# Attention phase with half-row score slots: ordering of the running row minimum on the Vector engine, reviewed with the slot schedule and PSUM hand-offs around it

A Trainium2 kernel in raw Bass, reviewed for correctness before it was run.

## The reference

~~~python
import numpy as np
import jax
import jax.numpy as jnp
def _softmax(x, axis=-1):
    return jax.nn.softmax(x, axis=axis)
def _gelu(x):
    return jax.nn.gelu(x, approximate=True)
def _silu(x):
    return jax.nn.silu(x)
def _sigmoid(x):
    return jax.nn.sigmoid(x)
def _layernorm(x, axis=-1, eps=1e-05):
    m = jnp.mean(x, axis=axis, keepdims=True)
    v = jnp.var(x, axis=axis, keepdims=True)
    return (x - m) / jnp.sqrt(v + eps)
def _scatter_add(tgt, idx, src, axis=0):
    return tgt.at[idx].add(src)
def _segment_sum(src, seg, n):
    return jax.ops.segment_sum(src, seg, n)
kernel_name = 'mk_decoder_preln_d1_seqx_r2_47ac77'
def setup_inputs(seed: int=0):
    np.random.seed(seed)
    _w = jnp.asarray
    def _rec_inputs():
        import jax
        import jax.numpy as jnp
        _rk = jax.random.key(seed)
        x = -0.0002928 + 1 * jax.random.normal(jax.random.fold_in(_rk, 1), (16, 224, 512), jnp.float32)
        _lenS = 224 - jax.random.randint(jax.random.fold_in(_rk, 7), (16,), 0, max(1, 224 // 4) + 1, jnp.int32)
        _lenS2 = 750 - jax.random.randint(jax.random.fold_in(_rk, 8), (16,), 0, max(1, 750 // 4) + 1, jnp.int32)
        _ctx_1024P = jax.random.normal(jax.random.fold_in(_rk, 11), (16, 16, 512), jnp.float32)
        _ctx_1024c = jax.random.dirichlet(jax.random.fold_in(_rk, 511), 0.3 * jnp.ones((16,), jnp.float32), (16, 750))
        _ctx_1024t = jnp.einsum('bsk,bkd->bsd', _ctx_1024c, _ctx_1024P)
        _ctx_1024t = _ctx_1024t * jax.lax.rsqrt(jnp.mean(jnp.square(_ctx_1024t)) + 1e-12) * 0.953939
        ctx_1024 = 0.000376506 + 0.999991 * (_ctx_1024t + 0.3 * jax.random.normal(jax.random.fold_in(_rk, 611), (16, 750, 512), jnp.float32))
        _validS = jnp.arange(224)[None, :] < _lenS[:, None]
        _validS2 = jnp.arange(750)[None, :] < _lenS2[:, None]
        _causal = jnp.tril(jnp.ones((224, 224), dtype=bool))
        mask_1x1xSxS2_fk1 = jnp.where(jnp.broadcast_to(_validS2[0:1, None, None, :], (1, 1, 224, 750)), 1.0, 0.0).astype(jnp.float32)
        return (x, ctx_1024, mask_1x1xSxS2_fk1)
    x, ctx_1024, mask_1x1xSxS2_fk1 = _rec_inputs()
    def _L0_attn_setup():
        import jax, jax.numpy as jnp
        import numpy as np
        D_MODEL, D_INNER, D_STATE, D_CONV, DT_RANK = (512, 1024, 16, 4, 64)
        EPS = 1e-05
        def _rmsnorm(x, w):
            x = x.astype(jnp.float32)
            return x * jax.lax.rsqrt(jnp.mean(x * x, axis=-1, keepdims=True) + EPS) * w
        def _mamba_block(residual, norm_w, W_in, conv_w, conv_b, W_x, W_dt, b_dt, A_log, D, W_out):
            B, L, _ = residual.shape
            hidden = _rmsnorm(residual, norm_w)
            residual = residual.astype(jnp.float32)
            xz = hidden @ W_in
            x, z = jnp.split(xz, 2, axis=-1)
            xc = jax.lax.conv_general_dilated(x.transpose(0, 2, 1), conv_w[:, None, :], (1,), [(D_CONV - 1, 0)], dimension_numbers=('NCH', 'OIH', 'NCH'), feature_group_count=D_INNER)
            x = jax.nn.silu((xc + conv_b[None, :, None]).transpose(0, 2, 1))
            x_dbl = x @ W_x
            dt = jax.nn.softplus(x_dbl[..., :DT_RANK] @ W_dt + b_dt)
            Bm = x_dbl[..., DT_RANK:DT_RANK + D_STATE]
            Cm = x_dbl[..., DT_RANK + D_STATE:]
            A = -jnp.exp(A_log)
            def step(h, inp):
                x_t, dt_t, B_t, C_t = inp
                dA = jnp.exp(dt_t[..., None] * A)
                h = dA * h + (dt_t * x_t)[..., None] * B_t[:, None, :]
                y = jnp.einsum('bdn,bn->bd', h, C_t)
                return (h, y)
            h0 = jnp.zeros((B, D_INNER, D_STATE), jnp.float32)
            xs = (x.transpose(1, 0, 2), dt.transpose(1, 0, 2), Bm.transpose(1, 0, 2), Cm.transpose(1, 0, 2))
            _, ys = jax.lax.scan(step, h0, xs)
            y = ys.transpose(1, 0, 2) + x * D
            y = y * jax.nn.silu(z)
            out = y @ W_out
            return residual + out
        key = jax.random.key(seed)
        ks = jax.random.split(key, 10)
        s = 0.02
        residual = jax.random.normal(ks[0], (2, 1024, D_MODEL), dtype=jnp.float32)
        norm_w = jnp.ones((D_MODEL,), jnp.float32)
        W_in = jax.random.normal(ks[1], (D_MODEL, 2 * D_INNER), jnp.float32) * s
        conv_w = jax.random.normal(ks[2], (D_INNER, D_CONV), jnp.float32) * s
        conv_b = jnp.zeros((D_INNER,), jnp.float32)
        W_x = jax.random.normal(ks[3], (D_INNER, DT_RANK + 2 * D_STATE), jnp.float32) * s
        W_dt = jax.random.normal(ks[4], (DT_RANK, D_INNER), jnp.float32) * s
        b_dt = jax.random.uniform(ks[5], (D_INNER,), jnp.float32, -4.0, -2.0)
        A_log = jnp.log(jnp.broadcast_to(jnp.arange(1, D_STATE + 1, dtype=jnp.float32), (D_INNER, D_STATE)))
        D = jnp.ones((D_INNER,), jnp.float32)
        W_out = jax.random.normal(ks[6], (D_INNER, D_MODEL), jnp.float32) * s
        return dict(residual=residual, norm_w=norm_w, W_in=W_in, conv_w=conv_w, conv_b=conv_b, W_x=W_x, W_dt=W_dt, b_dt=b_dt, A_log=A_log, D=D, W_out=W_out)
    _L0_attn_all = _L0_attn_setup()
    _L0_attn_in = {k: v for k, v in _L0_attn_all.items() if k in ('norm_w', 'W_in', 'conv_w', 'conv_b', 'W_x', 'W_dt', 'b_dt', 'A_log', 'D', 'W_out')}
    del _L0_attn_all
    def _L0_xattn_setup():
        import jax, jax.numpy as jnp
        import numpy as np
        D_MODEL = 512
        NUM_HEADS = 16
        DEPTH = D_MODEL // NUM_HEADS
        NEG_INF_SCALE = -1000000000.0
        def _split_heads(x):
            B, S, _ = x.shape
            return x.reshape(B, S, NUM_HEADS, DEPTH).transpose(0, 2, 1, 3)
        key = jax.random.key(seed)
        ks = jax.random.split(key, 12)
        B, S = (2, 1024)
        q = jax.random.normal(ks[0], (B, S, D_MODEL), dtype=jnp.float32)
        k = jax.random.normal(ks[1], (B, S, D_MODEL), dtype=jnp.float32)
        v = jax.random.normal(ks[2], (B, S, D_MODEL), dtype=jnp.float32)
        mask = jnp.triu(jnp.ones((S, S), dtype=jnp.float32), k=1)[None, None]
        scale = 1.0 / np.sqrt(D_MODEL)
        Wq = jax.random.normal(ks[3], (D_MODEL, D_MODEL), dtype=jnp.float32) * scale
        bq = jnp.zeros((D_MODEL,), dtype=jnp.float32)
        Wk = jax.random.normal(ks[4], (D_MODEL, D_MODEL), dtype=jnp.float32) * scale
        bk = jnp.zeros((D_MODEL,), dtype=jnp.float32)
        Wv = jax.random.normal(ks[5], (D_MODEL, D_MODEL), dtype=jnp.float32) * scale
        bv = jnp.zeros((D_MODEL,), dtype=jnp.float32)
        Wo = jax.random.normal(ks[6], (D_MODEL, D_MODEL), dtype=jnp.float32) * scale
        bo = jnp.zeros((D_MODEL,), dtype=jnp.float32)
        return {'v': v, 'k': k, 'q': q, 'mask': mask, 'Wq': Wq, 'bq': bq, 'Wk': Wk, 'bk': bk, 'Wv': Wv, 'bv': bv, 'Wo': Wo, 'bo': bo}
    _L0_xattn_all = _L0_xattn_setup()
    _L0_xattn_in = {k: v for k, v in _L0_xattn_all.items() if k in ('Wq', 'bq', 'Wk', 'bk', 'Wv', 'bv', 'Wo', 'bo')}
    del _L0_xattn_all
    def _L0_ffn_setup():
        import jax, jax.numpy as jnp
        import numpy as np
        def _binarize(w):
            alpha = jax.lax.stop_gradient(jnp.mean(jnp.abs(w), axis=1, keepdims=True))
            bw = alpha * jnp.sign(w)
            return w + jax.lax.stop_gradient(bw - w)
        key = jax.random.key(seed)
        k1, k2, k3, k4, k5 = jax.random.split(key, 5)
        D, H = (512, 2048)
        x = jax.random.normal(k1, (64, 196, D), dtype=jnp.float32)
        w1 = jax.random.normal(k2, (H, D), dtype=jnp.float32) * 0.02
        b1 = jax.random.normal(k3, (H,), dtype=jnp.float32) * 0.02
        w2 = jax.random.normal(k4, (D, H), dtype=jnp.float32) * 0.02
        b2 = jax.random.normal(k5, (D,), dtype=jnp.float32) * 0.02
        return {'x': x, 'w1': w1, 'b1': b1, 'w2': w2, 'b2': b2}
    _L0_ffn_all = _L0_ffn_setup()
    _L0_ffn_in = {k: v for k, v in _L0_ffn_all.items() if k in ('w1', 'b1', 'w2', 'b2')}
    del _L0_ffn_all
    return {'x': x, 'ctx_1024': ctx_1024, 'mask_1x1xSxS2_fk1': mask_1x1xSxS2_fk1, 'L0_attn_norm_w': _L0_attn_in['norm_w'], 'L0_attn_W_in': _L0_attn_in['W_in'], 'L0_attn_conv_w': _L0_attn_in['conv_w'], 'L0_attn_conv_b': _L0_attn_in['conv_b'], 'L0_attn_W_x': _L0_attn_in['W_x'], 'L0_attn_W_dt': _L0_attn_in['W_dt'], 'L0_attn_b_dt': _L0_attn_in['b_dt'], 'L0_attn_A_log': _L0_attn_in['A_log'], 'L0_attn_D': _L0_attn_in['D'], 'L0_attn_W_out': _L0_attn_in['W_out'], 'L0_xattn_Wq': _L0_xattn_in['Wq'], 'L0_xattn_bq': _L0_xattn_in['bq'], 'L0_xattn_Wk': _L0_xattn_in['Wk'], 'L0_xattn_bk': _L0_xattn_in['bk'], 'L0_xattn_Wv': _L0_xattn_in['Wv'], 'L0_xattn_bv': _L0_xattn_in['bv'], 'L0_xattn_Wo': _L0_xattn_in['Wo'], 'L0_xattn_bo': _L0_xattn_in['bo'], 'L0_ffn_w1': _L0_ffn_in['w1'], 'L0_ffn_b1': _L0_ffn_in['b1'], 'L0_ffn_w2': _L0_ffn_in['w2'], 'L0_ffn_b2': _L0_ffn_in['b2']}
def reference(x, ctx_1024, mask_1x1xSxS2_fk1, L0_attn_norm_w, L0_attn_W_in, L0_attn_conv_w, L0_attn_conv_b, L0_attn_W_x, L0_attn_W_dt, L0_attn_b_dt, L0_attn_A_log, L0_attn_D, L0_attn_W_out, L0_xattn_Wq, L0_xattn_bq, L0_xattn_Wk, L0_xattn_bk, L0_xattn_Wv, L0_xattn_bv, L0_xattn_Wo, L0_xattn_bo, L0_ffn_w1, L0_ffn_b1, L0_ffn_w2, L0_ffn_b2):
    import jax
    import jax.numpy as jnp
    def _L0_attn_ref(residual, norm_w, W_in, conv_w, conv_b, W_x, W_dt, b_dt, A_log, D, W_out):
        import jax, jax.numpy as jnp
        import numpy as np
        D_MODEL, D_INNER, D_STATE, D_CONV, DT_RANK = (512, 1024, 16, 4, 64)
        EPS = 1e-05
        def _rmsnorm(x, w):
            x = x.astype(jnp.float32)
            return x * jax.lax.rsqrt(jnp.mean(x * x, axis=-1, keepdims=True) + EPS) * w
        def _mamba_block(residual, norm_w, W_in, conv_w, conv_b, W_x, W_dt, b_dt, A_log, D, W_out):
            B, L, _ = residual.shape
            hidden = _rmsnorm(residual, norm_w)
            residual = residual.astype(jnp.float32)
            xz = hidden @ W_in
            x, z = jnp.split(xz, 2, axis=-1)
            xc = jax.lax.conv_general_dilated(x.transpose(0, 2, 1), conv_w[:, None, :], (1,), [(D_CONV - 1, 0)], dimension_numbers=('NCH', 'OIH', 'NCH'), feature_group_count=D_INNER)
            x = jax.nn.silu((xc + conv_b[None, :, None]).transpose(0, 2, 1))
            x_dbl = x @ W_x
            dt = jax.nn.softplus(x_dbl[..., :DT_RANK] @ W_dt + b_dt)
            Bm = x_dbl[..., DT_RANK:DT_RANK + D_STATE]
            Cm = x_dbl[..., DT_RANK + D_STATE:]
            A = -jnp.exp(A_log)
            def step(h, inp):
                x_t, dt_t, B_t, C_t = inp
                dA = jnp.exp(dt_t[..., None] * A)
                h = dA * h + (dt_t * x_t)[..., None] * B_t[:, None, :]
                y = jnp.einsum('bdn,bn->bd', h, C_t)
                return (h, y)
            h0 = jnp.zeros((B, D_INNER, D_STATE), jnp.float32)
            xs = (x.transpose(1, 0, 2), dt.transpose(1, 0, 2), Bm.transpose(1, 0, 2), Cm.transpose(1, 0, 2))
            _, ys = jax.lax.scan(step, h0, xs)
            y = ys.transpose(1, 0, 2) + x * D
            y = y * jax.nn.silu(z)
            out = y @ W_out
            return residual + out
        return _mamba_block(residual, norm_w, W_in, conv_w, conv_b, W_x, W_dt, b_dt, A_log, D, W_out)
    def _L0_xattn_ref(v, k, q, mask, Wq, bq, Wk, bk, Wv, bv, Wo, bo):
        import jax, jax.numpy as jnp
        import numpy as np
        D_MODEL = 512
        NUM_HEADS = 16
        DEPTH = D_MODEL // NUM_HEADS
        NEG_INF_SCALE = -1000000000.0
        def _split_heads(x):
            B, S, _ = x.shape
            return x.reshape(B, S, NUM_HEADS, DEPTH).transpose(0, 2, 1, 3)
        B, Sq, _ = q.shape
        qh = _split_heads(q @ Wq + bq)
        kh = _split_heads(k @ Wk + bk)
        vh = _split_heads(v @ Wv + bv)
        logits = jnp.einsum('bhqd,bhkd->bhqk', qh, kh) / jnp.sqrt(jnp.asarray(DEPTH, dtype=jnp.float32))
        logits = logits + mask * NEG_INF_SCALE
        attn = jax.nn.softmax(logits, axis=-1)
        out = jnp.einsum('bhqk,bhkd->bhqd', attn, vh)
        out = out.transpose(0, 2, 1, 3).reshape(B, Sq, D_MODEL)
        return out @ Wo + bo
    def _L0_ffn_ref(x, w1, b1, w2, b2):
        import jax, jax.numpy as jnp
        import numpy as np
        def _binarize(w):
            alpha = jax.lax.stop_gradient(jnp.mean(jnp.abs(w), axis=1, keepdims=True))
            bw = alpha * jnp.sign(w)
            return w + jax.lax.stop_gradient(bw - w)
        bw1 = _binarize(w1)
        h = jnp.einsum('bsd,hd->bsh', x, bw1) + b1
        h = jax.nn.gelu(h, approximate=False)
        bw2 = _binarize(w2)
        out = jnp.einsum('bsh,dh->bsd', h, bw2) + b2
        return out
    x = x + _L0_attn_ref(_layernorm(x, axis=-1), L0_attn_norm_w, L0_attn_W_in, L0_attn_conv_w, L0_attn_conv_b, L0_attn_W_x, L0_attn_W_dt, L0_attn_b_dt, L0_attn_A_log, L0_attn_D, L0_attn_W_out)
    x = x + _L0_xattn_ref(ctx_1024, ctx_1024, _layernorm(x, axis=-1), mask_1x1xSxS2_fk1, L0_xattn_Wq, L0_xattn_bq, L0_xattn_Wk, L0_xattn_bk, L0_xattn_Wv, L0_xattn_bv, L0_xattn_Wo, L0_xattn_bo)
    x = x + _L0_ffn_ref(_layernorm(x, axis=-1), L0_ffn_w1, L0_ffn_b1, L0_ffn_w2, L0_ffn_b2)
    return x
_drawn_inputs = setup_inputs
def setup_inputs(seed=0):
    import zlib
    import numpy as np
    out = dict(_drawn_inputs(seed))
    spreads = {'L0_attn_norm_w': (1.0, 0.6),
     'L0_attn_conv_b': (0.0, 0.8),
     'L0_attn_D': (1.0, 0.6),
     'L0_xattn_bq': (0.0, 2.0),
     'L0_xattn_bk': (0.0, 2.0),
     'L0_xattn_bv': (0.0, 2.0),
     'L0_xattn_bo': (0.0, 2.0)}
    factors = {'L0_attn_W_in': 8.0,
     'L0_attn_conv_w': 8.0,
     'L0_attn_W_x': 8.0,
     'L0_attn_W_dt': 8.0,
     'L0_attn_b_dt': 8.0,
     'L0_attn_A_log': 8.0,
     'L0_attn_W_out': 8.0,
     'L0_ffn_b1': 200.0,
     'L0_ffn_b2': 200.0,
     'ctx_1024': 8.0,
     'L0_xattn_Wq': 8.0,
     'L0_xattn_Wk': 8.0,
     'L0_xattn_Wv': 8.0,
     'L0_xattn_Wo': 8.0,
     'L0_ffn_w1': 64.0,
     'L0_ffn_w2': 58.293}
    for name, (base, spread) in spreads.items():
        noise = np.random.default_rng([zlib.crc32(name.encode()), seed]).standard_normal(out[name].shape)
        drawn = base * np.exp(spread * noise) if base else spread * noise
        out[name] = jnp.asarray(drawn.astype(out[name].dtype))
    for name, factor in factors.items():
        out[name] = (out[name] * factor).astype(out[name].dtype)
    return out
~~~

## The kernel before

This version failed with a data race:

~~~text
RaceCondition: Single-core race (core 0)
WRITE(b_half_min) without proper synchronization with prior op READ(b_half_min) which is DVE instruction #1684, but this WRITE is only synchronized with DVE instructions through #1683.
Prior Instruction I-32126 : DVE TensorTensor wait:S[b_ttr]>=8 out=[dt.float32@b_nmax_set:[[8, 112], [1, 4]]] in=[dt.float32@b_half_min_set:[[8, 112], [1, 4]], dt.float32@b_half_min_set+4:[[8, 112], [1, 4]]] op=AluOpType.min  update:S[b_nmax]++1
Current Instruction I-32128 : DVE TENSOR_TENSOR_REDUCE_ADD_MIN wait:S[b_s_ps]>=3 out=[dt.float32@b_sc1_set:[[3000, 112], [1, 375]], dt.float32@b_half_min_set:[[8, 112], [1, 1]]] in=[dt.float32@b_sps_set:[[2048, 112], [1, 375]], dt.float32@b_mask_set+750:[[1500, 112], [1, 375]], 300000000000000000000000000000000000000, -1] isa_opcode=174 verify=True op_name=TENSOR_TENSOR_REDUCE_ADD_MIN rd1_en=True subdim=0 shape=CustomDveShape.TTSS imm2=0.0 row=1 perf_max=0 stateful=False 
~~~

Parts that the change does not touch are left out, as marked.

~~~python
from contextlib import ExitStack
import numpy as np
import concourse.bass as bass
from concourse import mybir
P = 128
F32 = mybir.dt.float32
F32R = mybir.dt.float32r
ALU = mybir.AluOpType
ACT = mybir.ActivationFunctionType
AX_X = mybir.AxisListType.X
BANK = 512
EPS = 1e-5
NEG_INF_SCALE = -1e9
LOG1P_SMALL = 2.0 ** -8
class Memory:
    def __init__(self, nc, stack, prefix):
        self.nc, self.stack, self.prefix = nc, stack, prefix
    def sbuf(self, name, shape, dtype=F32):
        return self.stack.enter_context(self.nc.sbuf_tensor(self.prefix + name, shape, dtype))
    def arena(self, name, shape):
        self.sbuf(name, shape)
        return self.nc.sbuf_base - int(np.prod(shape[1:])) * 4
    def inside(self, name, shape, start, dtype=F32):
        return self.nc.alloc_sbuf_tensor_at(self.prefix + name, shape, dtype, offset=start)
    def psum(self, name, shape):
        return self.stack.enter_context(self.nc.psum_tensor(self.prefix + name, shape, F32))
    def semaphores(self, *names):
        self.signals = {n: self.nc.alloc_semaphore(self.prefix + n) for n in names}
# ... lines 29 to 64 left out
def mamba_phase(nc, t, x1_dram, bc_dram, du_dram, v_dram, mv1, wsum, shared):
    B, L, D = t["x"].shape
    TT = L // 2
    KD = D // P
    DI = t["W_out"].shape[0]
    M = DI // P
    R = t["W_dt"].shape[0]
    N = bc_dram.shape[1] // 2
    G4 = 4
    DG = P // G4
    Q = N // G4
    TAPS = t["conv_w"].shape[1]
    DA = 2
    RING = 8
    REPS = 3
    PAIRS = M // 2
    SLOTS = G4 * M
    ROW = L + 1
    CHUNK = Q * ROW
    BANKS = 3
    ZS = 3
    XS = 4
    EARLY = 6
    AHEAD = 5
    WINS = len(shared.w_in)
    KC = 125
    CHUNKS = t["ctxT"].shape[2] // KC
    V_SLOTS = (1, 5, 10, 12, 26, 30)
    assert TT <= P and 2 * L <= BANK and R + 2 * N <= P and CHUNK <= 2 * BANK and R == 64 and DG == 32
    pe, act, dve, pool, sp = nc.tensor, nc.scalar, nc.vector, nc.gpsimd, nc.sync
    with ExitStack() as stack:
# ... lines 96 to 136 left out
        S = mem.semaphores(
# ... lines 138 to 149 left out
        ALL = B * SLOTS
# ... lines 151 to 163 left out
        def tensor_program():
# ... lines 165 to 183 left out
            def transpose_h(b):
                pe.wait_ge(S["h"], 2 * (b + 1))
                for half in range(2):
                    bank = take_bank(("hT", b, half), "hT", 2 * b + half + 1)
                    for k in range(2 * half, 2 * half + 2):
                        for i in range(2):
                            col = (k % 2) * L + i * TT
# ... lines 191 to 260 left out
        def scalar_program():
# ... lines 262 to 291 left out
            def keep_hT(b):
                if b:
                    act.wait_ge(S["z_ps"], PAIRS * b)
                for half in range(2):
                    act.wait_ge(S["hT_ps"], 2 * b + half + 1)
                    for j in range(2):
                        k = 2 * half + j
                        e = act.activation(hT[:, k, :], work[:, bank_of["hT", b, half], j * L:(j + 1) * L],
                                           ACT.Copy, scale=norm_w[:, k:k + 1])
                    e.then_inc(S["hT"], 1)
# ... lines 302 to 325 left out
            def silus_x(b):
                act.wait_ge(S["conv"], PAIRS * (b + 1))
                if b:
                    act.wait_ge(S["du_out"], 16 * b)
                for half in halves:
                    act.activation(xs[:, half, :], conv[:, half, :], ACT.Silu).then_inc(S["xs"], 1)
                act.preload_act_table_set("natural_log_exp_and_others")
            def silus_z(b):
                act.wait_ge(S["z"], PAIRS * (b + 1))
                for half in halves:
                    act.activation(zs[b % ZS][:, half, :], zs[b % ZS][:, half, :], ACT.Silu).then_inc(S["zs"], 1)
                act.preload_act_table_set("natural_log_exp_and_others")
            def keep_xd(b):
# ... lines 339 to 358 left out
            def softplus_log(b, pair):
# ... lines 360 to 364 left out
                act.activation(conv[:, cols, :], conv[:, cols, :], ACT.Relu, bias=log_small[:]).then_inc(S["log_part"], 1)
            def skip(b, half):
                if b >= 2:
                    act.wait_ge(S["o_ps"], 2 * (b - 1))
                for m in range(half * M // 2, (half + 1) * M // 2):
                    e = act.activation(yT[b % 2][:, m, :], xs[:, m, :], ACT.Copy, scale=d_skip[:, m:m + 1])
                e.then_inc(S["skip"], 1)
# ... lines 372 to 715 left out
def attention_phase(nc, t, x1_dram, x2_dram, v_dram, mv_dram, mv1, mv2, shared):
    B, D, KEYS = t["ctxT"].shape
    L = x1_dram.shape[1]
    TT = L // 2
    KD = D // P
    HEADS = 16
    DH = D // HEADS
    GROUP = P // DH
    GROUPS = HEADS // GROUP
    SLOTS = HEADS
    KC = 125
    CHUNKS = KEYS // KC
    HALF = KEYS // 2
    HPAD = HALF + HALF % 2
    KPAD = 2 * HPAD
    PAIRS = CHUNKS // 2
    RAWS = 4
    SCALE = float(DH) ** -0.5
    N_ALL = B * SLOTS
    assert KC * CHUNKS == KEYS and CHUNKS % 2 == 0 and 2 * L <= BANK and HPAD <= BANK
    pe, act, dve, pool, sp = nc.tensor, nc.scalar, nc.vector, nc.gpsimd, nc.sync
    with ExitStack() as stack:
# ... lines 738 to 759 left out
        half_min = mem.sbuf("half_min", [TT, 2, GROUP])
        nmax = mem.sbuf("nmax", [TT, 2, GROUP])
        esum = mem.sbuf("esum", [TT, 2, HEADS])
        rsum = mem.sbuf("rsum", [TT, 2, GROUP])
# ... lines 764 to 770 left out
        S = mem.semaphores(
            "weights", "wq_in", "rows", "mask_in", "wo_in", "w1_in", *(f"raw{i}" for i in range(RAWS)),
            "xin0", "xin1", "xout0", "xout1", "pads", "row_var", "row_log", "row_guess", "rstd",
            "ln", "res", "unit", "hT", "ctx_hi", "ctx_lo", "k32", "q32", "v0", "v1", "bv", "bo",
            "s_ps", "bq", "mask", "ttr", "nmax", "exp", "t_ps", "pt_act", "pt_dve",
            "rwide", "rb", "pv", "oT", "x2", "x2_read", "stats", "stats_out", "dve_step")
        TERMS = ((0, 0), (0, 1), (1, 0))
# ... lines 778 to 786 left out
        def tensor_program():
# ... lines 788 to 808 left out
            def project_k(b, g, half):
                G = b * GROUPS + g
                bank = take_bank(("k", G, half), "k32", 2 * G + half + 1)
                pe.wait_ge(S["ctx_lo"], KD * (b + 1))
                cols = slice(half * HPAD, (half + 1) * HPAD)
                for n, (i, j) in enumerate(TERMS):
                    for k in range(KD):
                        mm = pe.matmul(ups[:, bank, 0:HPAD], wk[i][:, k, g * P:(g + 1) * P], ctx[j][:, k, cols],
                                       start=(n == 0 and k == 0), stop=(n == 2 and k == KD - 1))
                signal(("k", G, half), mm)
            def value_bias():
                bank = take_bank("bv", "bo", 1)
# ... lines 821 to 824 left out
                                   start=(k == 0), stop=(k == KD - 1))
                signal("bv", mm)
            def project_q(b, g):
                G = b * GROUPS + g
                bank = take_bank(("q", G, 0), "q32", G + 1)
                pe.wait_ge(S["hT"], 2 * (b + 1))
                if G == 0:
                    pe.wait_ge(S["wq_in"], 16)
                for k in range(KD):
                    mm = pe.matmul(ups[:, bank, 0:L], wq[:, k, g * P:(g + 1) * P], hT[:, k, :],
                                   start=(k == 0), stop=(k == KD - 1))
                signal(("q", G, 0), mm)
            def scores(n):
                G, i, half = n // GROUP, n // 2 % 2, n % 2
                pe.wait_ge(S["k32"], 2 * (G + 1))
                pe.wait_ge(S["q32"], G + 1)
                if n:
                    pe.wait_ge(S["ttr"], GROUP * n)
                for j in range(GROUP):
                    rows = slice(j * DH, (j + 1) * DH)
                    mm = pe.matmul(sps[0:TT, j, 0:HALF], q32[G % 2][rows, i * TT:(i + 1) * TT],
                                   k32[G % 2][rows, half * HALF:(half + 1) * HALF], start=True, stop=True)
                mm.then_inc(S["s_ps"], 1)
            def transpose_p(m, pair):
                tile = m * PAIRS + pair
                pe.wait_ge(S["exp"], 2 * m + (1 if pair == 0 else 2))
                if tile >= 2:
                    n, before = pairs_of(tile - 2)
                    if before == 1:
                        pe.wait_ge(S["pt_dve"], n + 1)
                    else:
                        pe.wait_ge(S["pt_act"], 2 * n + before // 2 + 1)
                for c in range(4):
                    head, chunk = divmod(4 * pair + c, CHUNKS)
                    mm = pe.transpose(tps[0:KC, tile % 2, c * TT:(c + 1) * TT],
                                      sc[m // 2 % 2][:, 2 * (m % 2) + head, chunk * KC:(chunk + 1) * KC],
                                      ident[0:TT, 0:TT])
                mm.then_inc(S["t_ps"], 1)
            def spread_sums(G):
                bank = take_bank(("r", G, 0), "rb", G + 1)
                pe.wait_ge(S["rwide"], G + 1)
                for i in range(2):
                    mm = pe.matmul(ups[:, bank, i * TT:(i + 1) * TT], rwide[:, i].rearrange("p j d -> p (j d)"),
                                   ident[0:TT, 0:TT], start=True, stop=True)
                signal(("r", G, 0), mm)
            def weigh_v(b, g):
                G = b * GROUPS + g
                bank = take_bank(("pv", G, 0), "oT", G + 1)
                pe.wait_ge(S["pt_act"], 2 * GROUP * (G + 1))
                pe.wait_ge(S["pt_dve"], GROUP * (G + 1))
                pe.wait_ge(S[f"v{b % 2}"], 16 * (b // 2 + 1))
                for c in range(CHUNKS):
                    for j in range(GROUP):
                        mm = pe.matmul(ups[j * DH:(j + 1) * DH, bank, 0:L],
                                       v[b % 2][:, c, (g * GROUP + j) * DH:(g * GROUP + j + 1) * DH],
                                       pT[G % 2][:, :, j * CHUNKS + c, :], start=(c == 0), stop=(c == CHUNKS - 1))
                mm.then_inc(S["pv"], 1)
            def out_proj(b, i):
                bank = take_bank(("o", b, i), "x2", 2 * b + i + 1)
                pe.wait_ge(S["oT"], GROUPS * (b + 1))
                for g in range(GROUPS):
                    mm = pe.matmul(ups[0:TT, bank, :], oT[b % 2][:, g, i * TT:(i + 1) * TT], wo[:, g, :],
                                   start=(g == 0), stop=(g == GROUPS - 1))
                signal(("o", b, i), mm)
            pe.wait_ge(S["weights"], 16 * 4)
            value_bias()
            for slot in slots:
                before = 2 <= slot <= N_ALL + 1
                if 0 <= slot < N_ALL:
                    scores(slot)
                if before:
                    transpose_p(slot - 2, 0)
                for b in range(B):
                    at = slot - b * SLOTS
                    if -6 <= at < -6 + SLOTS and (at + 6) % 4 == 0:
                        project_k(b, (at + 6) // 4, 0)
                    if -5 <= at < -5 + SLOTS and (at + 5) % 4 == 0:
                        project_k(b, (at + 5) // 4, 1)
                    if -4 <= at < -4 + SLOTS and (at + 4) % 4 == 0:
                        project_q(b, (at + 4) // 4)
                    if 6 <= at < 6 + SLOTS and (at - 6) % 4 == 0:
                        weigh_v(b, (at - 6) // 4)
                if before:
                    transpose_p(slot - 2, 1)
                for b in range(B):
                    at = slot - b * SLOTS
                    if at == -5:
                        transpose_h(b, 0)
                        transpose_h(b, 1)
                    if 6 <= at < 6 + SLOTS and (at - 6) % 4 == 0:
                        spread_sums(b * GROUPS + (at - 6) // 4)
                    if at == SLOTS + 4:
                        out_proj(b, 0)
                    if at == SLOTS + 7:
                        out_proj(b, 1)
                if before:
                    transpose_p(slot - 2, 2)
        def scalar_program():
            def keep_hT(b, part):
                act.wait_ge(S["unit"], unit_of["hT", b, part])
                if b:
                    act.wait_ge(S["unit"], unit_of["q", b * GROUPS - 1, 0])
                act.activation(hT[:, 2 * part:2 * part + 2, :],
                               ups[:, bank_of["hT", b, part], 0:2 * L].rearrange("p (k l) -> p k l", k=2),
                               ACT.Copy).then_inc(S["hT"], 1)
            def keep_k(G, half):
                g = G % GROUPS
                act.wait_ge(S["unit"], unit_of["k", G, half])
                if G >= 2:
                    act.wait_ge(S["s_ps"], GROUP * (G - 1))
                act.activation(k32[G % 2][:, half * HPAD:(half + 1) * HPAD], ups[:, bank_of["k", G, half], 0:HPAD],
                               ACT.Identity, bias=bk[:, g:g + 1]).then_inc(S["k32"], 1)
            def keep_q(G):
                g = G % GROUPS
                act.wait_ge(S["unit"], unit_of["q", G, 0])
                if G == 0:
                    act.wait_ge(S["bq"], 1)
                if G >= 2:
                    act.wait_ge(S["s_ps"], GROUP * (G - 1))
                act.activation(q32[G % 2][:], ups[:, bank_of["q", G, 0], 0:L], ACT.Identity, bias=bq[:, g:g + 1],
                               scale=SCALE).then_inc(S["q32"], 1)
            def exponentials(m):
                G, block = m // GROUP, m // 2
                act.wait_ge(S["nmax"], block + 1)
                if G >= GROUPS:
                    act.wait_ge(S["rwide"], G - GROUPS + 1)
                for j in range(2 * (m % 2), 2 * (m % 2) + 2):
                    head = G % GROUPS * GROUP + j
                    act.activation(sc[block % 2][:, j, :], sc[block % 2][:, j, :], ACT.Exp, scale=-1.0,
                                   bias=nmax[:, block % 2, j:j + 1],
                                   accum_out=esum[:, block % 2, head:head + 1]).then_inc(S["exp"], 1)
            def keep_pT(m, pair):
                tile = m * PAIRS + pair
                act.wait_ge(S["t_ps"], tile + 1)
                if m >= 2 * GROUP:
                    act.wait_ge(S["pv"], m // GROUP - 1)
                act.activation(place(m, pair), transposed(tile), ACT.Copy).then_inc(S["pt_act"], 1)
            def keep_sums(G):
                act.wait_ge(S["unit"], unit_of["r", G, 0])
                if G:
                    act.wait_ge(S["oT"], G)
                act.activation(rb[:], ups[:, bank_of["r", G, 0], 0:L], ACT.Copy).then_inc(S["rb"], 1)
            def sign_w1(k):
                act.wait_ge(S["w1_in"], 16)
                act.activation(shared.s1[:, k, :], shared.raw_1[:, k, :], ACT.Sign)
            for slot in slots:
                before = 2 <= slot <= N_ALL + 1
                if slot == -6:
                    act.dma_start(mask[:], t["mask"].rearrange("(i p) k -> p i k", p=TT)).then_inc(S["mask_in"], 16)
                if slot - N_ALL - 3 in range(KD):
                    sign_w1(slot - N_ALL - 3)
                if before:
                    exponentials(slot - 2)
                    keep_pT(slot - 2, 0)
                for b in range(B):
                    at = slot - b * SLOTS
                    if -6 <= at < -6 + SLOTS and (at + 6) % 4 == 0:
                        keep_k(b * GROUPS + (at + 6) // 4, 0)
                    if -5 <= at < -5 + SLOTS and (at + 5) % 4 == 0:
                        keep_k(b * GROUPS + (at + 5) // 4, 1)
                    if -4 <= at < -4 + SLOTS and (at + 4) % 4 == 0:
                        keep_q(b * GROUPS + (at + 4) // 4)
                for b in range(B):
                    at = slot - b * SLOTS
                    if at == -5:
                        keep_hT(b, 0)
                        keep_hT(b, 1)
                    if 6 <= at < 6 + SLOTS and (at - 6) % 4 == 0:
                        keep_sums(b * GROUPS + (at - 6) // 4)
                if before:
                    keep_pT(slot - 2, 2)
        def vector_program(steps):
            def normalise(b):
                dve.wait_ge(S[f"xin{b % 2}"], 16 * (b // 2 + 1))
                if b:
                    dve.wait_ge(S["unit"], unit_of["hT", b - 1, 1])
                else:
                    dve.wait_ge(S["rstd"], 1)
                for i in range(2):
                    e = dve.tensor_scalar(ln[:, i, :], xt[b % 2][:, i, :], mv1[:, 2 * b + i, 0:1],
                                          rstd[:, 2 * b + i:2 * b + i + 1], ALU.subtract, ALU.mult)
                e.then_inc(S["ln"], 1)
            def split_ctx(b, k):
                n = b * KD + k
                dve.wait_ge(S[f"raw{n % RAWS}"], 16 * (n // RAWS + 1))
                if b:
                    dve.wait_ge(S["unit"], unit_of["k", b * GROUPS - 1, 1])
                dve.tensor_copy(ctx[0][:, k, :], raw[n % RAWS][:]).then_inc(S["ctx_hi"], 1)
            def widen_bv():
                dve.tensor_copy(bv_wide[:], bv[:].unsqueeze(2).broadcast_to([P, KD, TT])).then_inc(S["bv"], 1)
            def fold_bv():
                dve.wait_ge(S["unit"], unit_of["bv"])
                dve.wait_ge(S["rows"], 16)
                dve.tensor_tensor(bo[0:TT, :], bo[0:TT, :], ups[0:TT, bank_of["bv"], :], ALU.add).then_inc(S["bo"], 1)
            def negate_and_mask(n):
                block, half = n // 2, n % 2
                cols = slice(half * HALF, (half + 1) * HALF)
                dve.wait_ge(S["s_ps"], n + 1)
                if n == 0:
                    dve.wait_ge(S["mask"], 1)
                if half == 0 and block >= 2:
                    dve.wait_ge(S["t_ps"], 2 * PAIRS * (block - 1))
                for j in range(GROUP):
                    dve.tensor_tensor_reduce(
                        out=sc[block % 2][:, j, cols], in0=sps[0:TT, j, 0:HALF], in1=mask[:, block % 2, cols],
                        scale=-1.0, scalar=3.0e38, op0=ALU.add, op1=ALU.min,
                        accum_out=half_min[:, half, j:j + 1]).then_inc(S["ttr"], 1)
                if half:
                    dve.wait_ge(S["ttr"], GROUP * (n + 1))
                    dve.tensor_tensor(nmax[:, block % 2, :], half_min[:, 0, :], half_min[:, 1, :],
                                      ALU.min).then_inc(S["nmax"], 1)
            def keep_pT(m):
                tile = m * PAIRS + 1
                dve.wait_ge(S["t_ps"], tile + 1)
                if m >= 2 * GROUP:
                    dve.wait_ge(S["pv"], m // GROUP - 1)
                dve.tensor_copy(place(m, 1), transposed(tile)).then_inc(S["pt_dve"], 1)
            def invert_sums(b, g):
                G = b * GROUPS + g
                dve.wait_ge(S["exp"], 2 * GROUP * (G + 1))
                if G:
                    dve.wait_ge(S["unit"], unit_of["r", G - 1, 0])
                steps.after(dve.reciprocal(rsum[:], esum[:, :, g * GROUP:(g + 1) * GROUP]))
                steps.settle()
                for i in range(2):
                    e = dve.tensor_copy(rwide[:, i], rsum[:, i, :].unsqueeze(2).broadcast_to([TT, GROUP, DH]))
                e.then_inc(S["rwide"], 1)
            def scale_o(b, g):
                G = b * GROUPS + g
                dve.wait_ge(S["pv"], G + 1)
                dve.wait_ge(S["rb"], G + 1)
                if b >= 2:
                    dve.wait_ge(S["unit"], unit_of["o", b - 2, 1])
                dve.tensor_tensor(oT[b % 2][:, g, :], ups[:, bank_of["pv", G, 0], 0:L], rb[:],
                                  ALU.mult).then_inc(S["oT"], 1)
            def add_residual(b, i):
                dve.wait_ge(S["unit"], unit_of["o", b, i])
                dve.wait_ge(S["res"], b + 1)
                dve.tensor_tensor(xt[b % 2][:, i, :], xt[b % 2][:, i, :], ups[0:TT, bank_of["o", b, i], :],
                                  ALU.add).then_inc(S["x2"], 1)
            def row_stats(b):
                dve.wait_ge(S["x2"], 2 * (b + 1))
                if b:
                    dve.wait_ge(S["stats"], b)
                for i in range(2):
                    e = dve.bn_stats(stats[:, i, :], xt[b % 2][:, i, :])
                e.then_inc(S["x2_read"], 1)
                dve.wait_ge(S["x2_read"], b + 1)
                for i in range(2):
                    e = dve.bn_aggr(mv2[:, 2 * b + i, :], stats[:, i, :])
                e.then_inc(S["stats"], 1)
            dve.wait_ge(S["weights"], 16 * 4)
            widen_bv()
            for slot in slots:
                before = 2 <= slot <= N_ALL + 1
                if slot == -6:
                    fold_bv()
                    dve.tensor_scalar(bq[:], bq[:], SCALE, None, ALU.mult).then_inc(S["bq"], 1)
                if slot == -1:
                    dve.wait_ge(S["mask_in"], 16)
                    dve.tensor_scalar(mask[:], mask[:], NEG_INF_SCALE, None, ALU.mult).then_inc(S["mask"], 1)
                for b in range(B):
                    at = slot - b * SLOTS
                    if 7 <= at < 7 + SLOTS and (at - 7) % 4 == 0:
                        scale_o(b, (at - 7) // 4)
                if 0 <= slot < N_ALL:
                    negate_and_mask(slot)
                for b in range(B):
                    at = slot - b * SLOTS
                    if at in (-8, -7):
                        split_ctx(b, 2 * (at + 8))
                        split_ctx(b, 2 * (at + 8) + 1)
                    if at == -6:
                        normalise(b)
                    if 6 <= at < 6 + SLOTS and (at - 6) % 4 == 0:
                        invert_sums(b, (at - 6) // 4)
                    if at == SLOTS + 8:
                        row_stats(b)
                if before:
                    keep_pT(slot - 2)
                for b in range(B):
                    at = slot - b * SLOTS
                    if at == SLOTS + 4:
                        add_residual(b, 0)
                    if at == SLOTS + 7:
                        add_residual(b, 1)
        def gpsimd_program():
            last = []
            def in_order():
                if last:
                    pool.wait_ge(*last.pop())
            def split_ctx(b, k):
                n = b * KD + k
                pool.wait_ge(S["ctx_hi"], n + 1)
                if b:
                    pool.wait_ge(S["unit"], unit_of["k", b * GROUPS - 1, 1])
                in_order()
                pool.tensor_tensor(ctx[1][:, k, :], raw[n % RAWS][:], ctx[0][:, k, :].bitcast(F32),
                                   ALU.subtract).then_inc(S["ctx_lo"], 1)
                last.append((S["ctx_lo"], n + 1))
            def add_bo(b):
                pool.wait_ge(S["ln"], b + 1)
                in_order()
                if b == 0:
                    pool.wait_ge(S["bo"], 1)
                for i in range(2):
                    e = pool.tensor_tensor(xt[b % 2][:, i, :], xt[b % 2][:, i, :], bo[0:TT, :], ALU.add)
                e.then_inc(S["res"], 1)
                last.append((S["res"], b + 1))
            for slot in slots:
                for b in range(B):
                    at = slot - b * SLOTS
                    if at in (-8, -7):
                        split_ctx(b, 2 * (at + 8))
                        split_ctx(b, 2 * (at + 8) + 1)
                    if at == -6:
                        add_bo(b)
        def sync_program():
            def load_x1(b):
                if b >= 2:
                    sp.wait_ge(S[f"xout{b % 2}"], 16 * (b // 2))
                    sp.wait_ge(S["x2_read"], b - 1)
                sp.dma_start(xt[b % 2][:], x1_dram[b].rearrange("(i p) d -> p i d", p=TT)).then_inc(S[f"xin{b % 2}"], 16)
            def load_ctx(b, k):
                n = b * KD + k
                if n >= RAWS:
                    sp.wait_ge(S["ctx_lo"], n - RAWS + 1)
                sp.dma_start(raw[n % RAWS][:, 0:KEYS],
                             t["ctxT"][b].rearrange("(k p) s -> p k s", p=P)[:, k, :]).then_inc(S[f"raw{n % RAWS}"], 16)
            def store_x2(b):
                sp.wait_ge(S["x2"], 2 * (b + 1))
                sp.dma_start(x2_dram[b].rearrange("(i p) d -> p i d", p=TT), xt[b % 2][:]).then_inc(S[f"xout{b % 2}"], 16)
            def store_stats(b):
                sp.wait_ge(S["stats"], b + 1)
                sp.dma_start(mv_dram[b].rearrange("(i p) c -> p i c", p=TT),
                             mv2[:, 2 * b:2 * b + 2, :]).then_inc(S["stats_out"], 16)
            def load_v(b):
                if b >= 2:
                    sp.wait_ge(S["pv"], GROUPS * (b - 1))
                sp.dma_start(v[b % 2][:], v_dram[b].rearrange("(c p) d -> p c d", p=KC)).then_inc(S[f"v{b % 2}"], 16)
            def load_w1():
                sp.wait_ge(S["unit"], unit_of["k", B * GROUPS - 1, 1])
                sp.dma_start(shared.raw_1[:], t["w1T"].rearrange("(k p) f -> p k f", p=P)).then_inc(S["w1_in"], 16)
            sp.wait_ge(S["pads"], RAWS)
            for slot in slots:
                if slot == N_ALL - 6:
                    load_w1()
                for b in range(B):
                    at = slot - b * SLOTS
                    if at in (-13, -12):
                        load_ctx(b, 2 * (at + 13))
                        load_ctx(b, 2 * (at + 13) + 1)
                    if at == -8:
                        load_x1(b)
                    if at == -4:
                        load_v(b)
                    if at == SLOTS + 8:
                        store_x2(b)
                        store_stats(b)
            sp.wait_ge(S["stats_out"], 16 * B)
            for b in range(B - 2, B):
                sp.wait_ge(S[f"xout{b % 2}"], 16 * (b // 2 + 1))
        for tile in raw:
            dve.memset(tile[:, KEYS:KPAD], 0.0).then_inc(S["pads"], 1)
        for dst, src in ((ident[:], t["ident"]), (bq[:], t["bq"]), (bk[:], t["bk"]), (bv[:], t["bv"])):
            act.dma_start(dst, src).then_inc(S["weights"], 16)
        act.dma_start(wq[:], t["Wq"].rearrange("(k p) n -> p k n", p=P)).then_inc(S["wq_in"], 16)
        act.dma_start(wo[:], t["Wo"].rearrange("(k p) n -> p k n", p=P)).then_inc(S["wo_in"], 16)
        act.dma_start(bo[:], t["bo"].partition_broadcast(P)).then_inc(S["rows"], 16)
        dve_steps = Steps(dve, S["dve_step"])
        rstd_of_rows(act, dve_steps, mem, S, mv1, rstd)
        act.wait_ge(S["weights"], 16 * 4)
        tensor_program()
        scalar_program()
        vector_program(dve_steps)
        gpsimd_program()
        sync_program()
        mem.end()
def ffn_phase(nc, t, x2_dram, mv_dram, out, wsum, shared):
    B, L, D = x2_dram.shape
    TILES = 4
    T = TILES * P
    STEPS = B * L // T
    KD = D // P
    F = t["w1"].shape[0]
    FT = F // P
    LAG = 2
    assert T <= BANK and D <= BANK and B * L % T == 0 and wsum.shape[1] == FT + F // D * KD
    pe, act, dve, pool, sp = nc.tensor, nc.scalar, nc.vector, nc.gpsimd, nc.sync
    with ExitStack() as stack:
        mem = Memory(nc, stack, "c_")
        s1 = shared.s1
        place = mem.arena("w2", [P, FT, D])
        w2, s2 = mem.inside("raw_w2", [P, FT, D], place), mem.inside("s2", [P, FT, D], place, F32R)
        b1 = mem.sbuf("b1", [P, FT])
        b2 = mem.sbuf("b2", [P, D])
        ident = mem.sbuf("ident", [P, P])
        ones = mem.sbuf("ones", [P, P])
        alpha1 = mem.sbuf("alpha1", [P, FT])
        alpha2 = mem.sbuf("alpha2", [P, KD])
        diag = mem.sbuf("diag", [P, KD, P])
# ... lines 1226 to 1237 left out
        S = mem.semaphores(
# ... lines 1239 to 1247 left out
        ALL = STEPS * FT
# ... lines 1249 to 1438 left out
def decoder_layer(nc, t, out):
    B, L, D = t["x"].shape
    TT = L // 2
    N = (t["W_x"].shape[1] - t["W_dt"].shape[0]) // 2
    F = t["w1"].shape[0]
    x1_dram = nc.dram_tensor("x1_scratch", (B, L, D), F32).ap()
    x2_dram = nc.dram_tensor("x2_scratch", (B, L, D), F32).ap()
    mv_dram = nc.dram_tensor("mv_scratch", (B, L, 2), F32).ap()
    bc_dram = nc.dram_tensor("bc_scratch", (B, 2 * N, L), F32).ap()
    du_dram = nc.dram_tensor("du_scratch", (B, P, t["W_out"].shape[0] // P, 2, L), F32).ap()
    v_dram = nc.dram_tensor("v_scratch", (B, t["ctxT"].shape[2], D), F32).ap()
# ... lines 1450 to 1458 left out
def kernel(**inputs):
# ... lines 1460 to 1473 left out
    arrays = {"x": i["x"], "ctxT": i["ctx_1024"].transpose(0, 2, 1), "mask": i["mask_1x1xSxS2_fk1"][0, 0],
              "ident": np.eye(P, dtype=np.float32), "fold": np.tile(np.eye(32, dtype=np.float32), (4, 1)), **mamba, **xattn, **ffn}
    arrays = {k: np.ascontiguousarray(a) for k, a in arrays.items()}
    nc = bacc.Bacc("TRN2", target_bir_lowering=False, num_devices=1)
    t = {k: nc.dram_tensor(k + "_dram", a.shape, mybir.dt.from_np(a.dtype), kind="ExternalInput").ap()
         for k, a in arrays.items()}
    out = nc.dram_tensor("out_dram", i["x"].shape, F32, kind="ExternalOutput").ap()
# ... lines 1481 to 1484 left out
~~~

## The change

The cross-attention phase handles a block of 112 query rows for four heads in two slots, one per half of the 750 keys. Each slot writes negated, masked logits to `sc` and a per-head minimum to `half_min`; the second slot merges both minima into `nmax`. The change makes the first slot of every later block wait for the previous block's `nmax`, so that `half_min` is overwritten only after it has been read. The wait counts one increment per block and is met by an earlier instruction of the same engine.

~~~diff
--- before.py
+++ after.py
@@ -1021,8 +1021,10 @@
                 cols = slice(half * HALF, (half + 1) * HALF)
                 dve.wait_ge(S["s_ps"], n + 1)
                 if n == 0:
                     dve.wait_ge(S["mask"], 1)
+                if half == 0 and block:
+                    dve.wait_ge(S["nmax"], block)
                 if half == 0 and block >= 2:
                     dve.wait_ge(S["t_ps"], 2 * PAIRS * (block - 1))
                 for j in range(GROUP):
                     dve.tensor_tensor_reduce(
~~~

## The check

The check is the build for the chip, then a run in the instruction-level simulator with its race detector on. The run must end, and the outputs must be finite and agree with the reference within bounds. The ways it can end:

A. it passes
B. a data race: two accesses to the same memory (SBUF, PSUM or DRAM) that nothing orders, a PSUM bank conflict among them
C. a semaphore race: a wait that different increments can meet, or an increment or clear that is not ordered with a wait and can change what the wait sees
D. deadlock or hang: instructions wait on each other for ever, whether the build finds the cycle, the simulator stops, or the run times out
E. NaN or inf turns up in an output or on the way
F. wrong values: finite, but they differ from the reference by more than the check allows
G. a read of memory that was never written or still holds another tile's data, or an access out of bounds
H. the build refuses the kernel: no space, an operand or instruction that the hardware rules do not allow, or a check of the builder such as low-precision accumulation
I. the chip stops the program with an error

## The review, before the run

**The reported race.** `half_min` is written by the four reduces of each slot and read by the `ALU.min` that increments `S["nmax"]`.
- Block k now starts with `dve.wait_ge(S["nmax"], block)`. Blocks 0..k-1 have each incremented once, earlier in the same queue, so the wait orders the pair and cannot block by itself.
- The half-1 writes follow it in program order.
- The read side already has `dve.wait_ge(S["ttr"], GROUP * (n + 1))`.

**Other buffers, found ordered.**
- `sc` and `nmax`: `t_ps >= 2 * PAIRS * (block - 1)` covers every transpose of block-2, and those waited for `exp`.
- `sps`: `scores(n)` waits `ttr >= 4n`.
- `tps`: `transpose_p` waits for the evacuation of tile-2, by `pt_dve` or `pt_act`.
- `rsum` and `rwide`: `unit_of["r", G - 1, 0]` follows `rwide`, so the previous copies are done.
- `esum`: `rwide >= G - GROUPS + 1`. `pT`: `pv >= m // GROUP - 1`.
- `xt`: `xout`, `x2_read` and `res`. `stats`: `stats >= b`. `raw`: `ctx_lo`.
- Signs and scales (negated logits, `scale=-1.0`, `bq` times SCALE) agree with the reference.

**PSUM budget.** The earlier error prints `sps` with a partition stride of 2048 fp32, which is four banks. `tps` holds two tiles of 448 columns, so two more. The Trainium skill's page "PSUM — Partial Sum Buffer" gives eight banks per partition and at most one bank per matmul output. That leaves at most two banks for `ups`, shared by k, q, hT, pv, r, bv and out units.

**Least trusted place: slot 6, the first slot that takes three `ups` units.** TensorE runs, in order:
1. `scores(6)`, after which `s_ps` = 7.
2. `transpose_p(4, 0)`.
3. `project_k(0, 3, 0)`, since at + 6 = 12. It takes one bank, released by `k32 >= 7`.
4. `weigh_v(0, 0)`. It takes the other bank, released by `oT >= 1`.
5. `transpose_p(4, 1)`.
6. `spread_sums(0)`. It calls `take_bank(("r", G, 0), "rb", G + 1)` and needs a bank.

Neither bank can come free:
- **The k bank.** ScalarE is in `keep_k(3, 0)`. With G = 3, `act.wait_ge(S["s_ps"], GROUP * (G - 1))` asks for 8. That data dependence is real: `k32[1]` is still read by group 1, whose last scores are n = 7. `scores(7)` is the first TensorE item of slot 7, behind the blocked `spread_sums(0)`. `k32` stays at 6.
- **The pv bank.** VectorE's `scale_o(0, 0)` in slot 7 waits `rb >= 1`. `keep_sums(0)` supplies it, but it sits behind `keep_k` on ScalarE and itself needs the r unit that TensorE has not issued.

The cycle is TensorE waiting for `k32`, ScalarE for `s_ps`, and TensorE again, with VectorE stuck on `rb`. No choice between two banks helps, because both occupants depend on work after `spread_sums(0)`.

**Why it was not seen before.** The earlier run stopped at n = 2. In slot 2, `keep_k(2, 0)` also waits one slot ahead (`s_ps >= 4`), but no pv or r unit exists yet, so TensorE reaches `scores(3)`. Slot 6 is the first with k, pv and r together. The new wait neither causes nor removes this.

**What could save it.** `take_bank` and the `ups` allocation are not shown. A third bank would break the cycle, but the budget leaves no room for one. The FFN phase and the `shared` overlays are also hidden; the FFN phase comes later.

A 0.13, B 0.05, C 0.01, D 0.76, E 0.01, F 0.02, G 0.01, H 0.01, I 0.00

Forecast: D

## The result

The version deadlocked.

~~~text
DeadlockException: Deadlock detected!
simulate(): machine quiescent with 24 timeline(s) still parked — deadlock:
  core 0 I-17983: parked on SemWait { wait: SyncWait { sync_type: semaphore, id: 125, ant_name: Some("b_k32"), wait_mode: sem_ge_imm, wait_value: Some(7), wait_reg: None }, receive_overhead_ns: 12 }
  core 0 I-28763: parked on SemWait { wait: SyncWait { sync_type: semaphore, id: 131, ant_name: Some("b_s_ps"), wait_mode: sem_ge_imm, wait_value: Some(8), wait_reg: None }, receive_overhead_ns: 8 }
  core 0 I-28765: parked on DeviceAcquire { device: Engine { engine: Activation, component: WAIT_STAGE }, role: OTHER, parts: DeviceParts { mask: 65535, mode: 0 } }
  core 0 I-28767: parked on DeviceAcquire { device: Engine { engine: Activation, component: WAIT_STAGE }, role: OTHER, parts: DeviceParts { mask: 65535, mode: 0 } }
  core 0 I-28769: parked on DeviceAcquire { device: Engine { engine: Activation, component: WAIT_STAGE }, role: OTHER, parts: DeviceParts { mask: 65535, mode: 0 } }
  core 0 I-28770: parked on DeviceAcquire { device: Engine { engine: Activation, component: WAIT_STAGE }, role: OTHER, parts: DeviceParts { mask: 65535, mode: 0 } }
  core 0 I-28772: parked on DeviceAcquire { device: Engine { engine: Activation, component: WAIT_STAGE }, role: OTHER, parts: DeviceParts { mask: 65535, mode: 0 } }
  core 0 I-28774: parked on DeviceAcquire { device: Engine { engine: Activation, component: WAIT_STAGE }, role: OTHER, parts: DeviceParts { mask: 65535, mode: 0 } }
  core 0 I-32178: parked on SemWait { wait: SyncWait { sync_type: semaphore, id: 141, ant_name: Some("b_rb"), wait_mode: sem_ge_imm, wait_value: Some(1), wait_reg: None }, receive_overhead_ns: 7 }
  core 0 I-32180: parked on DeviceAcquire { device: Engine { engine: DVE, component: WAIT_STAGE }, role: OTHER, parts: DeviceParts { mask: 65535, mode: 0 } }
  core 0 I-32181: parked on DeviceAcquire { device: Engine { engine: DVE, component: WAIT_STAGE }, role: OTHER, parts: DeviceParts { mask: 65535, mode: 0 } }
  core 0 I-32182: parked on DeviceAcquire { device: Engine { engine: DVE, component: WAIT_STAGE }, role: OTHER, parts: DeviceParts { mask: 65535, mode: 0 } }
  core 0 I-32183: parked on DeviceAcquire { device: Engine { engine: DVE, component: WAIT_STAGE }, role: OTHER, parts: DeviceParts { mask: 65535, mode: 0 } }
  core 0 I-32185: parked on DeviceAcquire { device: Engine { engine: DVE, component: WAIT_STAGE }, role: OTHER, parts: DeviceParts { mask: 65535, mode: 0 } }
[cut]
~~~

## The repair

A later version passed the same check. Against the failing version:

~~~diff
--- before.py
+++ after.py
@@ -890,24 +890,24 @@
             value_bias()
             for slot in slots:
                 before = 2 <= slot <= N_ALL + 1
                 if 0 <= slot < N_ALL:
                     scores(slot)
                 if before:
                     transpose_p(slot - 2, 0)
                 for b in range(B):
                     at = slot - b * SLOTS
-                    if -6 <= at < -6 + SLOTS and (at + 6) % 4 == 0:
-                        project_k(b, (at + 6) // 4, 0)
-                    if -5 <= at < -5 + SLOTS and (at + 5) % 4 == 0:
-                        project_k(b, (at + 5) // 4, 1)
                     if -4 <= at < -4 + SLOTS and (at + 4) % 4 == 0:
-                        project_q(b, (at + 4) // 4)
+                        project_k(b, (at + 4) // 4, 0)
+                    if -3 <= at < -3 + SLOTS and (at + 3) % 4 == 0:
+                        project_k(b, (at + 3) // 4, 1)
+                    if -3 <= at < -3 + SLOTS and (at + 3) % 4 == 0:
+                        project_q(b, (at + 3) // 4)
                     if 6 <= at < 6 + SLOTS and (at - 6) % 4 == 0:
                         weigh_v(b, (at - 6) // 4)
                 if before:
                     transpose_p(slot - 2, 1)
                 for b in range(B):
                     at = slot - b * SLOTS
                     if at == -5:
                         transpose_h(b, 0)
                         transpose_h(b, 1)
@@ -972,24 +972,24 @@
                 if slot == -6:
                     act.dma_start(mask[:], t["mask"].rearrange("(i p) k -> p i k", p=TT)).then_inc(S["mask_in"], 16)
                 if slot - N_ALL - 3 in range(KD):
                     sign_w1(slot - N_ALL - 3)
                 if before:
                     exponentials(slot - 2)
                     keep_pT(slot - 2, 0)
                 for b in range(B):
                     at = slot - b * SLOTS
-                    if -6 <= at < -6 + SLOTS and (at + 6) % 4 == 0:
-                        keep_k(b * GROUPS + (at + 6) // 4, 0)
-                    if -5 <= at < -5 + SLOTS and (at + 5) % 4 == 0:
-                        keep_k(b * GROUPS + (at + 5) // 4, 1)
                     if -4 <= at < -4 + SLOTS and (at + 4) % 4 == 0:
-                        keep_q(b * GROUPS + (at + 4) // 4)
+                        keep_k(b * GROUPS + (at + 4) // 4, 0)
+                    if -3 <= at < -3 + SLOTS and (at + 3) % 4 == 0:
+                        keep_k(b * GROUPS + (at + 3) // 4, 1)
+                    if -3 <= at < -3 + SLOTS and (at + 3) % 4 == 0:
+                        keep_q(b * GROUPS + (at + 3) // 4)
                 for b in range(B):
                     at = slot - b * SLOTS
                     if at == -5:
                         keep_hT(b, 0)
                         keep_hT(b, 1)
                     if 6 <= at < 6 + SLOTS and (at - 6) % 4 == 0:
                         keep_sums(b * GROUPS + (at - 6) // 4)
                 if before:
                     keep_pT(slot - 2, 2)
@@ -1087,21 +1087,21 @@
                     dve.tensor_scalar(mask[:], mask[:], NEG_INF_SCALE, None, ALU.mult).then_inc(S["mask"], 1)
                 for b in range(B):
                     at = slot - b * SLOTS
                     if 7 <= at < 7 + SLOTS and (at - 7) % 4 == 0:
                         scale_o(b, (at - 7) // 4)
                 if 0 <= slot < N_ALL:
                     negate_and_mask(slot)
                 for b in range(B):
                     at = slot - b * SLOTS
-                    if at in (-8, -7):
-                        split_ctx(b, 2 * (at + 8))
-                        split_ctx(b, 2 * (at + 8) + 1)
+                    if at in (-6, -5):
+                        split_ctx(b, 2 * (at + 6))
+                        split_ctx(b, 2 * (at + 6) + 1)
                     if at == -6:
                         normalise(b)
                     if 6 <= at < 6 + SLOTS and (at - 6) % 4 == 0:
                         invert_sums(b, (at - 6) // 4)
                     if at == SLOTS + 8:
                         row_stats(b)
                 if before:
                     keep_pT(slot - 2)
                 for b in range(B):
@@ -1130,21 +1130,21 @@
                 if b == 0:
                     pool.wait_ge(S["bo"], 1)
                 for i in range(2):
                     e = pool.tensor_tensor(xt[b % 2][:, i, :], xt[b % 2][:, i, :], bo[0:TT, :], ALU.add)
                 e.then_inc(S["res"], 1)
                 last.append((S["res"], b + 1))
             for slot in slots:
                 for b in range(B):
                     at = slot - b * SLOTS
-                    if at in (-8, -7):
-                        split_ctx(b, 2 * (at + 8))
-                        split_ctx(b, 2 * (at + 8) + 1)
+                    if at in (-6, -5):
+                        split_ctx(b, 2 * (at + 6))
+                        split_ctx(b, 2 * (at + 6) + 1)
                     if at == -6:
                         add_bo(b)
         def sync_program():
             def load_x1(b):
                 if b >= 2:
                     sp.wait_ge(S[f"xout{b % 2}"], 16 * (b // 2))
                     sp.wait_ge(S["x2_read"], b - 1)
                 sp.dma_start(xt[b % 2][:], x1_dram[b].rearrange("(i p) d -> p i d", p=TT)).then_inc(S[f"xin{b % 2}"], 16)
             def load_ctx(b, k):
~~~

## Which parts matter

Each of these was run through the same check:

- the repair without its part at lines 1139 to 1141 (from `if at in (-8, -7):`) of the failing version: passed the check
- only the part of the repair at lines 899 to 904 (from `if -6 <= at < -6 + SLOTS and (at + 6) % 4 == 0:`) of the failing version: deadlocked, as before
- only the part of the repair at lines 981 to 986 (from `if -6 <= at < -6 + SLOTS and (at + 6) % 4 == 0:`) of the failing version: deadlocked, as before
- only the part of the repair at lines 1096 to 1098 (from `if at in (-8, -7):`) of the failing version: deadlocked, as before
- only the part of the repair at lines 1139 to 1141 (from `if at in (-8, -7):`) of the failing version: deadlocked, as before
- the repair without its part at lines 899 to 904 (from `if -6 <= at < -6 + SLOTS and (at + 6) % 4 == 0:`) of the failing version: deadlocked, as before

## Why

**The three waiters.** TensorE, ScalarE and VectorE run the same slots as separate queues, so it matters where in its queue each one stands.

- I-28763 waits for `b_s_ps` >= 8, and the entries behind it name the Activation engine. `act.wait_ge(S["s_ps"], GROUP * (G - 1))` gives 8 for G = 3. `k32` never reached 7, so this is `keep_k(3, 0)`, emitted in slot 6.
- I-32178 waits for `b_rb` >= 1, and the entries behind it name DVE. This is `scale_o(0, 0)`, the first VectorE item of slot 7. Its `pv` wait comes first and has passed, so TensorE has issued `weigh_v(0, 0)`.
- I-17983 waits for `b_k32` >= 7. `scores` asks only for even values. `project_k` registers `2 * G + half + 1`, which is 7 for G = 3, half 0, so this is a `take_bank` wait for the bank that k(3, 0) holds.

**Where TensorE stands.** It is past `weigh_v(0, 0)`. It is before `scores(7)`, whose own waits are met: `k32` 4, `q32` 2, and `ttr` 28, since VectorE has left slot 6. Otherwise `s_ps` would be 8. The only `take_bank` in that stretch is `spread_sums(0)`.

**The cycle.**
1. In slot 6 TensorE issues `scores(6)`, `project_k(0, 3, 0)` and `weigh_v(0, 0)`, then stops in `spread_sums(0)` for `k32` >= 7.
2. That increment comes from `keep_k(3, 0)` on ScalarE, which waits for `scores(7)`.
3. `scores(7)` is the first TensorE item of slot 7, behind `spread_sums(0)`.

VectorE is a victim: `keep_sums(0)` supplies `rb` but sits behind `keep_k(3, 0)`. From G = 2 on, `project_k` half 0 ran in slot 4G - 6, while the `scores` call its evacuation needs runs in slot 4G - 5.

**The diff under review.** The `nmax` wait is no part of the cycle. With it the run passed the n = 2 trip where the race had been reported, and so reached a cycle already present in the schedule.

**The repair.** Half 0 moves to slot 4G - 4, half 1 and q to 4G - 3. `keep_k(3, 0)` then runs in slot 8, after `scores(7)`, and slot 6 holds only the pv and r units. `scores(4G)` still finds its k and q. This cures the cycle; no ordering wait was dropped.

**Which parts.** The TensorE part is necessary, since the repair without it deadlocked, and not sufficient, since alone it deadlocked too. The ScalarE, VectorE and GpSimd parts alone also deadlocked. The GpSimd part (lines 1139 to 1141) is unnecessary: the repair passed without it.

Dropping only the ScalarE part or only the VectorE part was not run. By reading, both are needed:
- With ScalarE unmoved, `keep_k(2, 0)` in its slot 2 would await a unit from TensorE slot 4, while TensorE slot 3 awaits `exponentials(1)` behind it.
- With VectorE unmoved, `split_ctx(1, 0)` in slot 8 would await k(3, 1) from TensorE slot 9. There `transpose_p(7, 0)` stands before `project_k` and needs `keep_pT(6)`, which VectorE has behind `split_ctx`.

**Not settled.** `take_bank` and the `ups` allocation are left out. The value 7 shows that r reused k(3, 0)'s bank, which fits two banks in rotation. Where each partial repair stopped is not printed.

## On a chip

It would hang on a chip as well, because the cycle is made of semaphore waits in the engines' own program order. That rests on the code, and on the Trainium skill's page "Debugging Trainium Hangs", which lists an unsatisfiable set of semaphore waits as a cause of hangs.

## The review in hindsight

The review was right, in the letter and in the mechanism. The deciding step was to list TensorE's items of slot 6 in order and ask of each occupied bank what releases it: "`scores(7)` is the first TensorE item of slot 7, behind the blocked `spread_sums(0)`."

The three wait values in the printed part of the message, 7, 8 and 1, are the ones it predicted for `k32`, `s_ps` and `rb`. The bank count was an inference from the 2048-word stride in the earlier race message, the two `tps` tiles and the eight-bank limit, and the review said that `take_bank` was not shown. It also separated the new `nmax` wait from the cycle and gave the reason the earlier run had not reached it. One slip did not touch the forecast: slot 6 is not the first slot that takes three `ups` units. Slot -5 already takes k(0, 1) and both hT units of batch 0, but their evacuations wait for nothing in a later slot. Slot 6 is the first with k, pv and r together, as the review also said.

## What to carry to other kernels

When engines share a small rotating pool of banks, take each slot in turn and list the units taken in it with the instruction that frees each one. A unit whose evacuation waits for work in a later slot of the engine that takes the banks must not be resident when the same slot needs its bank again. Moving a producer means checking again where its waiters stand on the other engines: here the TensorE move alone deadlocked, and so did the rest without it, while the GpSimd part could stay where it was. When a run stopped at a race, nothing after that point has been tested, so review the rest of the schedule even if the change is one wait.
